# A change to a kernel

A Trainium2 kernel in Tile. Each change is traced through the code before it is run; then its result is given, and at the end why.

## The inputs

The reference program's inputs, by name, type and shape:

~~~text
x: float32 [4, 64, 64, 128]
L0_conv_in_proj_w: float32 [512, 128]
L0_conv_conv_w: float32 [256, 1, 3, 3]
L0_conv_conv_b: float32 [256]
L0_conv_x_proj_weight: float32 [4, 40, 256]
L0_conv_dt_projs_weight: float32 [4, 256, 8]
L0_conv_dt_projs_bias: float32 [4, 256]
L0_conv_A_logs: float32 [1024, 16]
L0_conv_Ds: float32 [1024]
L0_conv_out_norm_w: float32 [256]
L0_conv_out_norm_b: float32 [256]
L0_conv_out_proj_w: float32 [128, 256]
L1_conv_w1: float32 [128, 128, 16, 2]
L1_conv_w2: float32 [128, 128, 16, 2]
L1_conv_ff_w0: float32 [128, 512]
L1_conv_ff_b0: float32 [512]
L1_conv_ff_w1: float32 [512, 128]
L1_conv_ff_b1: float32 [128]
L1_conv_ln_g: float32 [128]
L1_conv_ln_b: float32 [128]
L2_conv_key_w: float32 [1, 16, 16, 9, 2]
L2_conv_key_skip_w: float32 [1, 16]
L2_conv_key_skip_b: float32 [16]
L2_conv_query_w: float32 [1, 16, 16, 9, 2]
L2_conv_query_skip_w: float32 [1, 16]
L2_conv_query_skip_b: float32 [16]
L2_conv_value_w: float32 [1, 16, 16, 9, 2]
L2_conv_value_skip_w: float32 [1, 16]
L2_conv_value_skip_b: float32 [16]
L2_conv_proj_w: float32 [16, 1, 32, 17, 2]
L2_conv_proj_skip_w: float32 [16, 1]
L2_conv_proj_skip_b: float32 [1]
L2_conv_norm1_g: float32 [1]
L2_conv_norm1_b: float32 [1]
L2_conv_attn_norm_g: float32 [1]
L2_conv_attn_norm_b: float32 [1]
L2_conv_norm2_g: float32 [1]
L2_conv_norm2_b: float32 [1]
L2_conv_mixer_w1: float32 [1, 1, 32, 17, 2]
L2_conv_mixer_skip_w1: float32 [1, 1]
L2_conv_mixer_skip_b1: float32 [1]
L2_conv_mixer_norm_g1: float32 [1]
L2_conv_mixer_norm_b1: float32 [1]
L2_conv_mixer_w2: float32 [1, 1, 32, 17, 2]
L2_conv_mixer_skip_w2: float32 [1, 1]
L2_conv_mixer_skip_b2: float32 [1]
L2_conv_mixer_norm_g2: float32 [1]
L2_conv_mixer_norm_b2: float32 [1]
L2_conv_mixer_out_g: float32 [1]
L2_conv_mixer_out_b: float32 [1]
L3_conv_qkv_w: float32 [384, 128]
L3_conv_qkv_b: float32 [384]
L3_conv_rpb: float32 [4, 13, 13]
L3_conv_proj_w: float32 [128, 128]
L3_conv_proj_b: float32 [128]
~~~

## The kernel

This version passes the check below. Parts that the changes do not touch are left out, as marked.

~~~python
import itertools
from contextlib import ExitStack
from copy import copy
import numpy as np
import concourse.bass as bass
import concourse.tile as tile
from concourse import mybir
from concourse.masks import make_identity
F32 = mybir.dt.float32
AF = mybir.ActivationFunctionType
ALU = mybir.AluOpType
AX = mybir.AxisListType
PSUM = bass.MemoryType.PSUM
P = 128
Q = 68
NB = 4
NT = 4096
DM = 128
NJ = NT // P
CH = 512
NCH = NT // CH
K4 = 4
WD = 32 * 129 * 16
NS = 16
DENSE = 6
class Shared:
    def __init__(self, tc, pool, A):
        nc = tc.nc
        self.nc, self.tc = nc, tc
        self.ident = pool.tile([P, P], F32, name="ident")
        make_identity(nc, self.ident)
        self.gmat = pool.tile([P, P], F32, name="gmat")
        nc.sync.dma_start(self.gmat, A["c_gmat"])
        self.eps5 = pool.tile([P, 1], F32, name="eps5")
        nc.vector.memset(self.eps5, 1e-5)
    def rstd(self, pool, var, shape, tag):
        r = pool.tile(shape, F32, name=tag)
        self.nc.scalar.activation(r, var, AF.Sqrt, bias=self.eps5[: shape[0]])
        self.nc.vector.reciprocal(r, r)
        return r
    def group_norm(self, src, psum, small, keep=None, tag="gt"):
        nc = self.nc
        st = small.tile([P, NCH, 6], F32, name="gn_st")
        for c in range(NCH):
            ps = psum.tile([P, CH], F32, name="gn_ps", tag=tag)
            for q in range(4):
                nc.tensor.transpose(ps[:, q * P : (q + 1) * P], src(4 * c + q), self.ident)
            nc.vector.bn_stats(st[:, c, :], ps)
            if keep is not None:
                nc.scalar.copy(keep[:, c * CH : (c + 1) * CH], ps)
        return self.group_scale(st, psum, small, tag)
    def group_scale(self, st, psum, small, tag, rstd=None):
        nc = self.nc
        mv = small.tile([P, 2], F32, name="gn_mv")
        nc.vector.bn_aggr(mv, st)
        g = psum.tile([P, 3], F32, name="gn_g", tag=tag)
        gm, gd, gv = g[:, 0:1], g[:, 1:2], g[:, 2:3]
        nc.tensor.matmul(gm, lhsT=self.gmat, rhs=mv[:, 0:1], start=True, stop=True)
        nc.vector.tensor_tensor(gd, mv[:, 0:1], gm, ALU.subtract)
        d = small.tile([P, 1], F32, name="gn_d")
        nc.vector.scalar_tensor_tensor(d, gd, gd, mv[:, 1:2], ALU.mult, ALU.add)
        nc.tensor.matmul(gv, lhsT=self.gmat, rhs=d, start=True, stop=True)
        s = (rstd or self.rstd)(small, gv, [P, 1], "gn_s")
        o = small.tile([P, 1], F32, name="gn_o")
        nc.vector.scalar_tensor_tensor(o, gm, -1.0, s, ALU.mult, ALU.mult)
        return s, o
def layer0(sh, A, x_in, x_out, scr, ahead):
    tc, nc = sh.tc, sh.nc
    with ExitStack() as ctx:
        pool = lambda name, bufs, **kw: ctx.enter_context(tc.tile_pool(name=name, bufs=bufs, **kw))
        wp = pool("l0w", 1)
        tmp = pool("l0tmp", 2)
        small = pool("l0small", 2)
# ... lines 74 to 97 left out
        def exp_rstd(pool, var, shape, tag):
            r = pool.tile(shape, F32, name=tag)
            nc.scalar.activation(r, var, AF.Ln, bias=sh.eps5[: shape[0]])
            nc.scalar.activation(r, r, AF.Exp, scale=-0.5)
# ... lines 102 to 104 left out
        A_neg = wp.tile([P, K4, 2, NS], F32, name="A_neg")
        nc.sync.dma_start(A_neg, A["A_logs"].rearrange("(k s p) n -> p k s n", k=K4, s=2))
        nc.scalar.activation(A_neg, A_neg, AF.Exp)
        nc.vector.tensor_scalar(A_neg, A_neg, -1.0, None, ALU.mult)
        D_sum = wp.tile([P, 2], F32, name="D_sum")
        nc.vector.tensor_reduce(D_sum, Ds.rearrange("p k s -> p s k"), AX.X, ALU.add)
        D_diag = wp.tile([P, 2, P], F32, name="D_diag")
        for s in range(2):
            nc.vector.tensor_scalar(D_diag[:, s, :], sh.ident, D_sum[:, s : s + 1], None, ALU.mult)
        taps = wp.tile([P, 2, 9, P], F32, name="taps")
        nc.sync.dma_start(taps, A["conv_rows"].partition_broadcast(P))
        for s in range(2):
# ... lines 117 to 123 stand in the diff
                    pm = bank("cv")
                dy, dx = divmod(t, 3)
                nc.tensor.matmul(
                    pm,
                    lhsT=taps[:, s, t, :],
                    rhs=xn[:, dy : dy + 8, dx : dx + 64],
# ... lines 130 to 136 stand in the diff
            later("act0", gather or by_columns, xo, scr(f"xw{b % 2}")[s], c, slots=10)
        def gates(b, c, v, bank, later, es=(None, None)):
            for s in range(2):
# ... lines 140 to 146 stand in the diff
            return xn
        def opening(bank, steps):
            pair = lambda name: tmp.tile([P, 2, CH], F32, name=name, tag="t4", bufs=4)
            waiting = {"dve": [], "act": []}
            def soon(place, f, *a, slots=1, **kw):
                if place == "dve" or f in gathers:
                    waiting[place[:3]].append(lambda: f(*a, **kw))
                else:
                    f(*a, **kw)
            now = lambda place, f, *a, slots=1, **kw: f(*a, **kw)
            wide = [None, None]
            def gather(xo, s, c):
                n = 4 if c < 4 else DENSE - 4
                first = c % 4 == 0
                if first:
# ... lines 162 to 165 left out
                if c % 4 == n - 1:
                    nc.sync.dma_start(
                        scr("xw0")[s].rearrange("p (w h) -> p w h", h=64)[:, :, 8 * c - 8 * n + 8 : 8 * c + 8],
                        t.rearrange("p h w -> p w h"),
                    )
            gathers = [lambda xo, dst, c, s=s: gather(xo, s, c) for s in range(2)]
            whole = lambda: tmp.tile([P, 2, CH, 4], F32, name="h", bufs=3).rearrange("p s t n -> p (s t n)")
            x = whole().rearrange("p (j d) -> p j d", d=DM)
            for c in range(NCH):
                nc.sync.dma_start(x[:, 4 * c : 4 * c + 4, :], tiles(x_in(0)[c * CH : (c + 1) * CH, :]))
            zeros = pair("zeros").rearrange("p s t -> p (s t)")[:, : WD // P]
            nc.vector.memset(zeros, 0.0)
            for name in ("W00", "W01", "W10", "W11"):
                for g in range(4):
                    nc.sync.dma_start(scr(name)[g].rearrange("(p f) -> p f", p=P), zeros)
            xt, v = whole(), whole()
            st = small.tile([P, NCH, 6], F32, name="gn_st")
            part = lambda t, c: t[:, c * CH : (c + 1) * CH]
            for c in range(NCH):
                pt = bank("gn_ps")
                for q in range(4):
                    nc.tensor.transpose(pt[:, q * P : (q + 1) * P], x[:, 4 * c + q, :], sh.ident)
                nc.vector.bn_stats(st[:, c, :], pt)
                nc.scalar.copy(part(xt, c), pt)
            s_, o_ = sh.group_scale(st, psm, small, "m", exp_rstd)
            grid = lambda t: t.rearrange("p (h w) -> p h w", w=64)
            xg, vg = grid(xt), grid(v)
            scaled = []
            def scale(c):
                nc.vector.tensor_scalar(part(xt, c), part(xt, c), s_, o_, ALU.mult, ALU.add)
                pv = bank("pv")
                nc.tensor.matmul(pv, lhsT=w_in[:, 1, :], rhs=part(xt, c), start=True, stop=True)
                nc.scalar.copy(part(v, c), pv)
            def padded(c):
                xn = rows()
                r0, r1 = max(8 * c - 1, 0), min(8 * c + 9, 64)
                for edge in ([0] if c == 0 else []) + ([9] if c == NCH - 1 else []):
                    nc.gpsimd.memset(xn[:, edge, :], 0.0)
                nc.gpsimd.tensor_copy(xn[:, r0 - 8 * c + 1 : r1 - 8 * c + 1, 1:65], xg[:, r0:r1])
                return xn
            def depthwise(c):
                both = pair("acc")
                acc = both[:, 0]
                ag = grid(acc)
                nc.vector.tensor_scalar(acc, part(v, c), dw[:, 4:5], None, ALU.mult)
                for t in (0, 1, 2, 3, 5, 6, 7, 8):
# ... lines 212 to 215 left out
                    src = vg[:, a + dy - 1 : z + dy - 1, w0 + dx - 1 : w1 + dx - 1]
                    nc.vector.scalar_tensor_tensor(out, src, dw[:, t : t + 1], out, ALU.mult, ALU.add)
                return both
            for c in range(2):
                scale(c)
            last = None
            for c in range(DENSE + 1):
                if c < DENSE:
                    if c + 2 < NCH:
                        scale(c + 2)
                    xn = padded(c)
                    pm = psy.tile([P, 2, 2 * P], F32, name=f"yT{c % 2}").rearrange("p r d -> p (r d)")
                    acc = depthwise(c)
                if last:
                    grown(0, c - 1, 0, last[0], soon, pair("e")[:, 0], gathers[0])
                    grown(0, c - 1, 1, last[1][:, 0], soon, last[1][:, 1], gathers[1])
# ... lines 232 to 238 stand in the diff
                    for f in waiting[place]:
                        f()
                    waiting[place].clear()
                for f in steps[c : c + 1]:
                    f()
            for c in range(DENSE + 2, NCH):
                nc.vector.tensor_scalar(part(xt, c), part(xt, c), s_, o_, ALU.mult, ALU.add)
            for c in range(DENSE, NCH):
                es = pair("e")
                for _ in gates(0, c, xg[:, 8 * c : 8 * c + 8], bank, now, (es[:, 0], es[:, 1])):
                    pass
            return [padded(c) for c in range(DENSE, NCH)]
# ... lines 251 to 301 stand in the diff
            def product():
                nc.vector.scalar_tensor_tensor(e, v, bias, e, ALU.add, ALU.mult)
                nc.sync.dma_start(dst, e)
            later("act0", nc.scalar.activation, e, v, AF.Exp, scale=-1.0, bias=minus)
            (log, a), (exp, b), c = wait
            later(log, nc.scalar.activation, e, e, AF.Ln, bias=1.0, slots=a)
            later(exp, nc.scalar.activation, e, e, AF.Exp, scale=-1.0, slots=b)
            later("dve", product, slots=c)
            return e
        def by_columns(xo, dst, c):
            xw = tmp.tile([P, 64, 8], F32, name="xw", tag="t2", bufs=4)
            nc.scalar.copy(xw.rearrange("p w h -> p h w"), xo.rearrange("p (h w) -> p h w", w=64))
            nc.sync.dma_start(dst.rearrange("p (w h) -> p w h", h=64)[:, :, 8 * c : 8 * c + 8], xw)
        kept = []
        def after(b, st, later, bands):
            for c in bands:
                yield "l"
                rows = slice(c * CH, (c + 1) * CH)
                if kept:
                    y = kept.pop()
                else:
                    y = tmp.tile([P, 4, 2 * P], F32, name="yf", tag="t4", bufs=4)
                    nc.sync.dma_start(y, tiles(scr(f"y2{b % 2}")[rows, :]))
                z = tmp.tile([P, 2, CH], F32, name="zf", tag="t4", bufs=4)
                nc.sync.dma_start(z, scr(f"z{b % 3}")[:, :, rows].rearrange("s p t -> p s t"))
                mv = small.tile([P, 4, 2], F32, name="ln_mv")
                for q in range(4):
                    nc.vector.bn_aggr(mv[:, q, :], st[:, 4 * c + q])
# ... lines 330 to 339 stand in the diff
                    pt = spare("pg")
                    for q in range(4):
                        nc.tensor.transpose(pt[:, q * P : (q + 1) * P], y[:, q, s * P : (s + 1) * P], sh.ident)
                    norm = dict(scale=on_w[:, s : s + 1], bias=on_b[:, s : s + 1])
                    later("act0", nc.scalar.activation, yg[:, s, :], pt, AF.Identity, **norm)
                yield "f"
                xr = tmp.tile([P, 4, DM], F32, name="xr", tag="t2", bufs=4)
                nc.sync.dma_start(xr, tiles(x_in(b)[rows, :]))
                if b < NB - 1:
                    yield "g"
                nc.gpsimd.tensor_tensor(yg, yg, z, ALU.mult)
                yield "m"
                op = spare("op").rearrange("p (q d) -> p q d", q=4)
                for q in range(4):
                    for s in range(2):
                        nc.tensor.matmul(
# ... lines 356 to 363 stand in the diff
            eng.dma_start(tiles(x_out(b)[rows, :]), xr)
        def fetch(b, k, c):
            u = tmp.tile([P, 2, CH], F32, name="u")
            pc = NCH - 1 - c if k >= 2 else c
            nc.sync.dma_start(
                u, scr(f"xw{b % 2}" if k % 2 else f"xr{b % 2}")[:, :, pc * CH : (pc + 1) * CH].rearrange("s p t -> p s t")
            )
            return u, (u[:, :, ::-1] if k >= 2 else u)
        def inputs(k, c, u, par, spare):
            bd, Wd = scr(f"B{(NCH * k + c) % 3}"), scr(f"W{k // 2}{par}")
            delta = tmp.tile([P, 2, CH], F32, name="delta")
            du = tmp.tile([P, 2, CH], F32, name="du")
            bank = {}
            outer = spare if spare is any_bank else free_bank
            def project():
                bank["x"] = outer("xd_ps")[0:48, :]
                for s in range(2):
                    nc.tensor.matmul(bank["x"], lhsT=w_x[:, s, k, :], rhs=u[:, s, :], start=(s == 0), stop=(s == 1))
            def rows():
                nc.scalar.copy(xd[0:24, :], bank["x"][0:24, :])
                nc.sync.dma_start(bd, xd[8:24, :])
            def blocks():
                Ct = tmp.tile([48, 32, 16], F32, name="Ct", bufs=1)[32:48]
                nc.scalar.copy(Ct, bank["x"][32:48, :].rearrange("n (a t) -> n t a", t=32))
# ... lines 388 to 391 left out
            def step(s):
                bank[s] = spare("dp")
                nc.tensor.matmul(bank[s], lhsT=w_dt[:, k, s * P : (s + 1) * P], rhs=xd, start=True, stop=True)
            def grown(s):
                nc.scalar.activation(delta[:, s, :], bank[s], AF.Exp)
            def logged(s):
                nc.scalar.activation(delta[:, s, :], delta[:, s, :], AF.Ln, bias=1.0)
            def limited(s):
                nc.vector.scalar_tensor_tensor(delta[:, s, :], delta[:, s, :], 88.0, bank[s], ALU.min, ALU.max)
            def weigh(s):
                nc.gpsimd.tensor_tensor(du[:, s, :], delta[:, s, :], u[:, s, :], ALU.mult)
            do = dict(x=project, xc=rows, cc=blocks)
            for s in range(2):
                for name, f in dict(d=step, e=grown, l=logged, m=limited, du=weigh).items():
# ... lines 406 to 411 left out
        spare = lambda name: psm.tile([P, CH], F32, name=name, tag="m")
        free_bank = lambda name: psy.tile([P, 2, 2 * P], F32, name=f"yT{int(first_out)}").rearrange("p r d -> p (r d)")
        ring = [0]
        def any_bank(name):
            ring[0] += 1
            return spare(name) if ring[0] % 4 == 0 else psx.tile([P, CH], F32, name=name, tag="x")
        orders = [(0, 1, 3, 2)] + [(1, 3, 0, 2)] * (NB - 1)
        units = [(b, k, c) for b in range(NB) for k in orders[b] for c in range(NCH)]
# ... lines 420 to 438 left out
        def transposed():
            nonlocal copied
            todo, copied = copied, None
            pt = None
            if queue:
# ... lines 444 to 446 left out
                pt = ps.tile([P, 4, 2, P], F32, name="pt")
                for j in range(4):
                    t0 = q * P + j * 32
                    for s in range(2):
                        nc.tensor.transpose(
                            pt[:, j, s, :], G["h"][:, s, t0 : t0 + 32, :].rearrange("p t n -> p (t n)"), sh.ident
# ... lines 453 to 457 left out
            if pt is not None:
                hT = tmp.tile([P, 4, 2 * P], F32, name="hT")
                copied = G, q, hT
                return lambda: nc.scalar.copy(hT, pt.rearrange("p j s d -> p j (s d)"))
            return lambda: None
        def products(G, q, hT):
# ... lines 464 to 493 left out
            if G["g"] == 3 and q % 2:
# ... lines 495 to 500 left out
                if k == 2:
                    for r in range(2):
                        nc.vector.bn_stats(U["st"][:, 4 * U["pc"] + 2 * e + r, 0, :], y[:, 2 * e + r, :])
                if q == 3 and U["last"]:
                    kept.append(y)
                elif q == 3:
                    nc.sync.dma_start(U["dst"](k), y)
        order = {mybir.EngineType.PE, mybir.EngineType.Activation, mybir.EngineType.DVE, mybir.EngineType.Pool}
        sides = []
        taken = 0
        TABLE = {
            (6, "pe"): ("x",),
            (7, "act1"): ("xc", "cc"),
            (7, "pe"): ("d0",),
            (8, "act0"): ("e0",),
            (8, "act2"): ("l0",),
            (9, "dve"): ("m0",),
            (9, "pe"): ("d1",),
            (10, "act0"): ("e1",),
            (10, "act2"): ("l1",),
            (11, "dve"): ("m1",),
            (10, "pool"): ("du0",),
            (12, "pool"): ("du1",),
        }
        SIDE = dict(
# ... lines 526 to 538 stand in the diff
            todo.setdefault((slot + slots, place), []).append(lambda: f(*a, **kw))
        def flush(place, at=None):
# ... lines 541 to 560 stand in the diff
                pc = NCH - 1 - c if rev else c
                dst = lambda n, pc=pc, b=b: tiles(scr(f"y2{b % 2}" if n == 2 else f"y{n}")[pc * CH : (pc + 1) * CH, :])
                delta, du = ready
                if c == 0:
                    state = small.tile([P, 2, NS], F32, name="state")
                    nc.gpsimd.memset(state, 0.0)
                unit = dict(last=i == len(units) - 1, k=k, pos=pos, rev=rev, pc=pc, u=u, yT=[None, None], started=set(), st=ln_st, dst=dst)
                Ws = unit["Ws"] = {}
                do = None
                def steps(n, place):
                    if do is not None:
                        for name in TABLE.get((n, place), ()):
                            do[name]()
                if len(units) - 12 <= i < len(units) - 8:
                    load_part(nc, ahead["x"], x_out(0), i - len(units) + 12)
                for n in range(NS):
                    slot = NS * i + n
                    g, q = divmod(n, 4)
                    if q == 0:
# ... lines 580 to 585 left out
                        G = dict(unit=unit, g=g, h=h, q=0)
                    dB = tmp.tile([P, 2, CH], F32, name="dB", bufs=3)
                    nc.gpsimd.tensor_tensor(dB, du, B_now[:, q : q + 1, :].to_broadcast([P, 2, CH]), ALU.mult)
                    flush("dve")
                    steps(n, "dve")
                    for s in range(2):
                        dA = psx.tile([P, CH], F32, name="dA", tag="x")
                        nc.scalar.activation(dA, delta[:, s, :], AF.Exp, scale=A_neg[:, k, s, n : n + 1])
# ... lines 594 to 598 left out
                    copy = transposed() if slot >= LAG else (lambda: None)
                    copy()
                    steps(n, "act2")
                    flush("act2")
# ... lines 603 to 605 left out
                    if q == 3:
                        queue.append(G)
                        if c < NCH - 1:
                            nc.sync.dma_start(state[:, :, 4 * g : 4 * g + 4], h[:, :, CH - 1, :])
                    if i + 1 < len(units):
                        if n == 1:
                            u_next, v_next = fetch(*units[i + 1])
                            do, ready_next, bd_next, Wd_next = inputs(*units[i + 1][1:], v_next, (i + 1) % 2, spare)
                    steps(n, "pe")
                    steps(n, "pool")
                    if n == 10:
                        y = unit["y"] = tmp.tile([P, 4, 2 * P], F32, name="y", tag="t4", bufs=4)
                        if pos > 0:
                            prior = orders[b][pos - 1]
                            if (k - prior) % 2:
                                src = scr(f"y{prior}").rearrange("(w q r) d -> r w q d", w=64, r=2)
                                for r in range(2):
                                    nc.sync.dma_start(y[64 * r : 64 * r + 64], src[r, :, 4 * pc : 4 * pc + 4, :])
                            else:
# ... lines 625 to 635 stand in the diff
                            d.step()
                    sides = [d for d in sides if d.need]
                if i + 1 < len(units):
                    u, bd, Wd, ready = u_next, bd_next, Wd_next, ready_next
                if i % per == per - 1:
                    slot += 1
                    if b + 1 < NB:
                        for d in sides:
                            d.finish(flush_all)
                    if b + 1 < NB:
                        sides = [Side(after(b, ln_st, later, range(NCH)), 8 * 7, NS * (i + 1) + 8, (28 if b + 2 < NB else 22) * NS)]
                elif b == NB - 1 and i % per == 3 * per // 4:
                    done = [NS * (i + 1 + n) + 8 for n in range(NCH)]
                    sides.append(Side(after(b, ln_st, later, range(NCH - 1, -1, -1)), 8 * 6, done[0], 1, done))
            st = ahead["pool"].tile([P, NCH, 6], F32, name="gn_st")
            counted = iter(range(NCH))
            def count():
                for c in itertools.islice(counted, 1):
                    pt = psx.tile([P, CH], F32, name="gn_ps", tag="x")
                    for q in range(4):
                        nc.tensor.transpose(pt[:, q * P : (q + 1) * P], ahead["x"][:, 4 * c + q, :], sh.ident)
                    nc.vector.bn_stats(st[:, c, :], pt)
            while queue or copied:
                copy = transposed()
                count()
                copy()
            for c in range(NCH):
                count()
            ahead["norm"] = sh.group_scale(st, psx, ahead["pool"], "x", exp_rstd)
# ... lines 665 to 673 stand in the diff
        return self.need == "c" and self.run % 9 > 0
    def due(self, slot):
        wait = self.need == "l" and self.loads and slot < self.loads[0]
        return not wait and slot >= self.free_at and self.done * self.slots <= (slot - self.first) * self.count
    def step(self):
        if self.need == "l" and self.loads:
            self.loads.pop(0)
        self.done += 1
        self.run = self.run + 1 if self.need == "c" else 0
        self.need = next(self.pieces, None)
    def finish(self, flush):
        while self.need:
            flush()
            self.step()
        flush()
def layer1_weights(sh, A, wp, wq):
# ... lines 690 to 702 left out
    w["rows"] = wq.tile([P, 3, P], F32, name="rows1")
    nc.scalar.dma_start(w["rows"], A["l1_rows"].partition_broadcast(P))
# ... lines 705 to 707 left out
def layer1_spectrum(sh, w, pools, x_dram, x, norm, out):
    nc = sh.nc
    big, tmp, small, ps = pools["big"], pools["tmp"], pools["small"], pools["ps"]
    if norm is None:
        st = small.tile([P, NCH, 6], F32, name="gn_st")
        for c in range(NCH):
            pt = ps.tile([P, CH], F32, name="gn_ps", tag="a")
            for q in range(4):
                nc.tensor.transpose(pt[:, q * P : (q + 1) * P], x[:, 4 * c + q, :], sh.ident)
            nc.vector.bn_stats(st[:, c, :], pt)
            yield
        norm = sh.group_scale(st, ps, small, "a")
        yield
    s_, o_ = norm
    o8 = small.tile([P, 1], F32, name="o8")
    nc.vector.tensor_scalar(o8, o_, 8.0, None, ALU.mult)
# ... lines 724 to 726 left out
    for axis in range(2):
# ... lines 728 to 732 left out
        for g in range(NJ // 4):
# ... lines 734 to 736 left out
            nc.scalar.activation(
                U.rearrange("p c m l -> p (c m) l")[:, :, 8 * g : 8 * g + 8],
                pu.rearrange("p (l k) -> p k l", l=8),
                AF.Identity,
                scale=s_,
# ... lines 742 to 744 left out
        if axis == 0:
            out["xa"] = tmp.tile([P, NJ, DM], F32, name="xa")
# ... lines 747 to 759 left out
        for g in range(4):
            pt = ps.tile([P, 4, P], F32, name="pt", tag="a")
            for q in range(4):
                l0 = 4 * (4 * g + q)
                nc.tensor.transpose(pt[:, q, :], G[:, l0 : l0 + 4].rearrange("p l m c -> p (l m c)"), sh.ident)
            GT = tmp.tile([P, 4, P], F32, name="GT1", bufs=2)
            nc.scalar.copy(GT, pt)
# ... lines 767 to 785 left out
def layer1_feed(sh, w, pools, x, hT, x_out, last):
    nc = sh.nc
    big, small, ps = pools["big"], pools["small"], pools["ps"]
    def first(c):
        h1 = big.tile([P, 4, CH], F32, name="h1", bufs=2)
        for f in range(4):
            pf = ps.tile([P, CH], F32, name="pf", tag="a")
            nc.tensor.matmul(pf, lhsT=w["ff0"][:, f, :], rhs=hT[:, c * CH : (c + 1) * CH], start=True, stop=True)
            nc.scalar.activation(h1[:, f, :], pf, AF.Relu, bias=w["b0"][:, f : f + 1])
        return h1
    h1_next = first(0)
    for c in range(NCH):
        h1 = h1_next
        if c + 1 < NCH:
            h1_next = first(c + 1)
        yield
        po = ps.tile([P, 4, DM], F32, name="po", tag="b")
# ... lines 803 to 807 left out
        row = lambda n: w["rows"][:, n, :].unsqueeze(1).to_broadcast([P, 4, DM])
        h2 = big.tile([P, 4, DM], F32, name="h2", bufs=2)
        nc.vector.tensor_tensor(h2, po, row(0), ALU.add)
        st = small.tile([P, 4, 6], F32, name="ln_st")
        mv = small.tile([P, 4, 2], F32, name="ln_mv")
        for q in range(4):
            nc.vector.bn_stats(st[:, q, :], h2[:, q, :])
            nc.vector.bn_aggr(mv[:, q, :], st[:, q, :])
        r = sh.rstd(small, mv[:, :, 1], [P, 4], "ln_r")
        for q in range(4):
            nc.vector.tensor_scalar(
                h2[:, q, :], h2[:, q, :], mv[:, q, 0:1], r[:, q : q + 1], ALU.subtract, ALU.mult
# ... lines 820 to 834 left out
def layer1(sh, A, x_in, x_out, l2w, wt, ahead):
    tc, nc = sh.tc, sh.nc
    with ExitStack() as ctx:
# ... lines 838 to 841 left out
        pools |= {"small": pool("l1small", 2), "ps": pool("l1ps", 4, space=PSUM)}
        hT = pools["tmp"].tile([P, NT], F32, name="hT")
        w = layer1_weights(sh, A, pools["tmp"], pools["big"])
        engines = {mybir.EngineType.SP}
        x, norm, fed = ahead["x"], ahead["norm"], iter(())
        setup = iter(())
        with tc.manual_schedule(engines=engines):
            for b in range(NB + 1):
                out = dict(b=b, hT=hT if b == 0 else None)
                if b < NB:
                    spectrum = layer1_spectrum(sh, w, pools, x_in(b), x, norm, out)
                    pieces = 32 + 9 * (norm is None)
                else:
                    spectrum, pieces = iter(()), 0
                turns = 2 * NCH if b > 0 else 1
                for n in range(turns):
                    next(fed, None)
                    for _ in range(pieces * n // turns, pieces * (n + 1) // turns):
                        next(spectrum)
                        next(setup, None)
                for _ in itertools.chain(spectrum, fed):
# ... lines 863 to 865 left out
                if b == 1:
                    ahead["close"]()
# ... lines 868 to 870 left out
                if b + 1 < NB:
                    x, norm = pools["big"].tile([P, NJ, DM], F32, name="x1", bufs=2), None
                    load_image(nc, x, x_in(b + 1))
            for _ in setup:
                pass
        return w2
def layer2_weights(sh, A, wp, setup, ps, wt, w):
    nc = sh.nc
    def load(name, shape, src, pool=wp, eng=nc.sync):
        w[name] = pool.tile(shape, F32, name=name)
        eng.dma_start(w[name], src)
        return w[name]
    load("an", [P, P], A["c_an2"])
# ... lines 884 to 891 left out
    rows = load("rows16", [P, 6, 16], A["l2_rows"].partition_broadcast(P), setup)
# ... lines 893 to 978 left out
class Pace:
    def __init__(self, nc):
        self.nc, self.free, self.t, self.first, self.aside = nc, {}, 0.0, None, False
# ... lines 982 to 993 left out
        self.free[name] = end
        if self.aside:
            return
        self.first = self.first or name
# ... lines 998 to 1009 left out
    def in_turn(self, works, together):
        works, active, now = iter(works), [], 0.0
        while True:
# ... lines 1013 to 1021 left out
            done = next(a[2], None)
# ... lines 1023 to 1031 left out
def layer2_image(sh, w, pools, x_in, x_out, scr, wt, parity, beside):
    nc = sh.nc
    big, tmp, small, ps = pools
# ... lines 1035 to 1048 left out
    def token_stats(src, st=None):
# ... lines 1050 to 1055 left out
        pm = held([P, 2, NJ], "in_pm")
# ... lines 1057 to 1071 left out
        nc.scalar.activation(sc, var, AF.Sqrt, bias=sh.eps5)
# ... lines 1073 to 1090 left out
    def dft_y(src, scale=None, then=None):
# ... lines 1092 to 1140 left out
    def at(t, u, g0):
# ... lines 1142 to 1152 left out
    s_, o_ = sh.group_scale(gst, ps, small, "a")
# ... lines 1154 to 1160 left out
    st = own([P, NJ, 6], "in_st")
    def scaled(g):
        if g % 2 == 0:
            return
        n = g // 2
        c = C4[n]
        xc = xg[:, c, :]
        eng = nc.vector if n in (2, 3) else nc.gpsimd
        nc.aside = n not in (2, 3)
        eng.tensor_tensor(xc, xc, so[:, 0:1, :].to_broadcast([P, 8, DM]), ALU.mult)
        eng.tensor_tensor(xc, xc, so[:, 1:2, :].to_broadcast([P, 8, DM]), ALU.add)
        rows = slice(1024 * n, 1024 * n + 1024)
        nc.sync.dma_start(scr_x[rows, :].rearrange("(j p) d -> p j d", p=P), xc)
        nc.aside = False
        if n > 0:
            counted(st, xg, range(8 * n - 8, 8 * n))
# ... lines 1177 to 1238 left out
    for v, r0, r1 in ((1, 0, 8), (2, 8, 9), (0, 9, 16), (3, 16, 17), (0, 17, 24), (1, 24, 32), (None, 0, 0)):
# ... lines 1240 to 1263 left out
    for n, (t1, t2) in enumerate(((0, 1), (1, 0), (2, 3))):
# ... lines 1265 to 1376 left out
    st = own([P, NJ, 6], "in_st")
# ... lines 1378 to 1397 left out
    def spectral(src, mix, beside=()):
# ... lines 1399 to 1415 left out
        st = own([P, NJ, 6], "in_st")
# ... lines 1417 to 1437 left out
    sp, st = yield from spectral(z, w["mix1"], residual())
# ... lines 1439 to 1461 left out
    def grown():
        for n, c in enumerate(C4):
            nc.gpsimd.tensor_scalar(m[:, c, :], m[:, c, :], scal(10), None, ALU.mult)
            yield
    sp, st = yield from spectral(m, w["mix2"], grown())
# ... lines 1467 to 1469 left out
    st = own([P, NJ, 6], "in_st")
# ... lines 1471 to 1481 left out
    for n, c in enumerate(C4):
        rows = slice(1024 * n, 1024 * n + 1024)
# ... lines 1484 to 1493 left out
def layer2(sh, w, wp, x_in, x_out, scr, wt):
    tc, nc = sh.tc, sh.nc
    with ExitStack() as ctx:
# ... lines 1497 to 1506 left out
        tmp, small, big = pool("l2tmp", 1), pool("l2small", 1), pool("l2big", 1)
# ... lines 1508 to 1511 left out
        free = [0, 1]
# ... lines 1513 to 1519 left out
def layer3(sh, A, x_in, out, v_pads):
    tc, nc = sh.tc, sh.nc
    tt = nc.vector.tensor_tensor
    with ExitStack() as ctx:
# ... lines 1524 to 1526 left out
        for name, shape, src in (
            ("qkv", [P, 3 * P], A["qkv_w"]),
            ("qkv_b", [P, 3], A["qkv_b"]),
            ("v_b", [P, P], A["v_b"].partition_broadcast(P)),
            ("rpb", [P, 2, 196], A["rpb"]),
            ("proj", [P, P], A["proj_w"]),
# ... lines 1533 to 1536 left out
        scale = 32**-0.5
# ... lines 1538 to 1549 left out
        big, tmp, small = pool("l3big", 2), pool("l3tmp", 2), pool("l3small", 4)
# ... lines 1551 to 1554 left out
        def front(b):
            ring = itertools.count()
            def bank(name):
                if b == 0 and next(ring) % 3:
                    return psS.tile([P, 2, CH], F32, name="ps3")[:, 0, :]
                return psM.tile([P, CH], F32, name=name, tag="m")
            x = big.tile([P, NJ, DM], F32, name="x3")
            load_image(nc, x, x_in(b))
            xn = big.tile([P, NT], F32, name="xn3")
# ... lines 1564 to 1573 left out
            s_, o_ = sh.group_scale(st, psM, small, "m")
# ... lines 1575 to 1579 left out
            for c in range(NCH):
# ... lines 1581 to 1591 left out
                rows = v_pads[b % 2][3 + 8 * c : 11 + 8 * c, 3:67, :].rearrange("(q r) c d -> r c q d", r=2)
# ... lines 1593 to 1595 left out
            for c in range(NCH):
# ... lines 1597 to 1600 left out
                nc.scalar.activation(
# ... lines 1602 to 1604 left out
                    bias=w["qkv_b"][:, 1:2],
                )
                yield
        def queries(b, by):
# ... lines 1609 to 1613 left out
            nc.scalar.activation(
# ... lines 1615 to 1617 left out
                bias=qb,
                scale=scale,
            )
            V = tmp.tile([98, 8, 2, P], F32, name="V3", bufs=3)
            for bx in range(8):
                for half in range(2):
                    r0 = 8 * by + 7 * half
                    nc.sync.dma_start(V[:, bx, half, :], v_pads[b % 2][r0 : r0 + 7, 8 * bx : 8 * bx + 14, :])
            return q, V
        def transpose(U, e, copy):
            pt = psT.tile([98, 2, 2, P], F32, name="pt3")
            for half in range(2):
                for hp in range(2):
                    nc.tensor.transpose(pt[:, half, hp, :], U["S"][:, e, hp, 98 * half : 98 * half + 98], sh.ident)
            U["PT"][e] = tmp.tile([98, 2, 2, P], F32, name="PT3", bufs=4)
            copy(U["PT"][e], pt)
# ... lines 1634 to 1649 left out
        later = []
        pieces = iter(())
        with tc.manual_schedule(engines=engines):
            for _ in front(0):
                pass
            rows = {0: queries(0, 0)}
            for s in range(NU + 6):
# ... lines 1657 to 1688 left out
                if s < NU:
# ... lines 1690 to 1698 left out
                    units[s] = dict(S=S, mx=mx, V=V, PT=[None, None])
                for f in later:
                    f()
                later = []
                if s - 5 in units:
# ... lines 1704 to 1719 left out
                    if o2 == 3:
# ... lines 1721 to 1724 left out
                        later.append(lambda a=(ob, oy, OT): project(*a))
                if p == 7 and b + 1 < NB and s < NU:
                    pieces = front(b + 1)
                if b2 == 2 and p < 30 and s < NU:
                    rows[s // 4 + 1] = queries(b, by + 1)
                next(pieces, None)
                if p == 31 and b + 1 < NB:
                    for _ in pieces:
                        pass
                    rows[s // 4 + 1] = queries(b + 1, 0)
                rows.pop(s // 4 - 1, None)
            for f in later:
                f()
def network(tc, A, out):
    nc = tc.nc
    with ExitStack() as ctx:
        const = ctx.enter_context(tc.tile_pool(name="const", bufs=1))
        dram = ctx.enter_context(tc.tile_pool(name="dram", bufs=1, space=bass.MemoryType.DRAM))
        sh = Shared(tc, const, A)
        x1, x2, x3 = ([dram.tile([NT, DM], F32, name=f"x{n}_{b}") for b in range(NB)] for n in (1, 2, 3))
        scr = [dram.tile([NT, DM], F32, name=f"scr{n}") for n in range(4)]
# ... lines 1746 to 1749 left out
        l0 |= {f"B{n}": dram.tile([NS, CH], F32, name=f"l0_B{n}") for n in range(3)}
        early = ExitStack()
        pool = early.enter_context(tc.tile_pool(name="l1x", bufs=1, side="right"))
        ahead = dict(pool=pool, x=pool.tile([P, NJ, DM], F32, name="x1"), close=early.close)
        layer0(sh, A, lambda b: A["x"][b], lambda b: x1[b], l0.__getitem__, ahead)
        l2w = ctx.enter_context(tc.tile_pool(name="l2w", bufs=1, reuse_waits="tile"))
        w2 = layer1(sh, A, lambda b: x1[b], lambda b: x2[b], l2w, wt, ahead)
        layer2(sh, w2, l2w, lambda b: x2[b], lambda b: x3[b], lambda n: scr[n], wt)
        v_pads = [dram.tile([70, 70, DM], F32, name=f"l3_v{n}") for n in range(2)]
        layer3(sh, A, lambda b: x3[b], lambda b: out[b], v_pads)
def constants():
# ... lines 1761 to 1765 left out
    c["c_sy1"] = np.kron(np.eye(4), np.stack([np.cos(a) * al, -np.sin(a) * al], 2).reshape(64, 32).T)
# ... lines 1767 to 1772 left out
    for blk, part in enumerate((0, 1, 1, 0)):
        quad[0, :, blk] = (cs, -sn)[part][:, :17]
        quad[1, :, blk] = (-sn, -cs)[part][:, :17]
    c["c_quad"] = quad.reshape(2, 128, Q)
# ... lines 1777 to 1791 left out
    c["c_sy2"] = sy.reshape(Q, 256)
# ... lines 1793 to 1803 left out
    c["c_qcol"] = qc.reshape(Q, 8)
# ... lines 1805 to 1816 left out
def lay_out(i):
# ... lines 1818 to 1820 left out
    col = lambda v: v.reshape(-1, P).T
    a["l0_cols"] = cat(
        [
# ... lines 1824 to 1827 left out
            i["L0_conv_conv_w"].reshape(2, P, 9)[1],
# ... lines 1829 to 1834 left out
    a["dt_bias"] = i["L0_conv_dt_projs_bias"].reshape(1, K4, 2 * P)
    a["A_logs"] = i["L0_conv_A_logs"]
    a["out_proj"] = i["L0_conv_out_proj_w"].T
    a["conv_rows"] = i["L0_conv_conv_w"].reshape(2, P, 9).transpose(0, 2, 1)
# ... lines 1839 to 1844 left out
    a["l2_scal"] = cat(
        [
            L2[k].reshape(1)
# ... lines 1848 to 1854 left out
    a["l2_rows"] = np.stack(
        [
            L2[k].reshape(-1).repeat(1 if L2[k].size == 16 else 16)
# ... lines 1858 to 1860 left out
    def quad(blocks):
        q = np.zeros((4, 17) + blocks[0].shape[1:], np.float32)
        for n, v in enumerate(blocks):
            q[n, : len(v)] = v
        return q.reshape((Q,) + q.shape[2:])
# ... lines 1866 to 1880 left out
    for n0, key in ((0, "query"), (5, "key")):
        wt = L2[f"{key}_w"][0].transpose(1, 2, 0, 3)
        sw, sb = L2[f"{key}_skip_w"][0], L2[f"{key}_skip_b"]
        for part in range(2):
            qk[:, 0:2, n0 + 2 * part] = wt[:, 1:, :, part].reshape(P, 1, 16)
# ... lines 1886 to 1895 left out
        else:
            qk[64, 2, 5:7] = sb
    a["l2_qk"] = qk
    a["qkv_w"] = i["L3_conv_qkv_w"].T
    a["qkv_b"] = col(i["L3_conv_qkv_b"])
    a["v_b"] = i["L3_conv_qkv_b"][2 * P :]
    rpb = np.full((2, 2, 8, 8, 14, 14), -1e30, np.float32)
    for r in range(8):
        for c in range(8):
            rpb[:, :, r, c, r : r + 7, c : c + 7] = i["L3_conv_rpb"].reshape(2, 2, 13, 13)[:, :, 3:10, 3:10]
    a["rpb"] = rpb.transpose(1, 2, 3, 0, 4, 5).reshape(P, 2, 196)
# ... lines 1907 to 1912 stand in the diff
    from concourse.bass_utils import run_bass_kernel_spmd
    nc = bacc.Bacc("TRN2", target_bir_lowering=False, num_devices=1)
    arrays, A = {}, {}
    for name, a in {**constants(), **lay_out({k: np.asarray(v) for k, v in inputs.items()})}.items():
        arrays[f"in_{name}"] = a
        A[name] = nc.dram_tensor(f"in_{name}", a.shape, mybir.dt.from_np(a.dtype), kind="ExternalInput").ap()
    out = nc.dram_tensor("out", (4, NT, DM), F32, kind="ExternalOutput").ap()
    with tile.TileContext(nc) as tc:
        network(tc, A, out)
    r = run_bass_kernel_spmd(nc, [arrays], core_ids=[0])
    return r.results[0]["out"].reshape(4, 64, 64, DM)
~~~

## The check

Each version is built for the chip and then run in the instruction-level simulator with its race detector on. The run must end, and the outputs must be finite and agree with the reference within bounds. A version can fail by a data race, a semaphore race, a deadlock, NaN or inf, wrong values, a read of memory that it has not written, or a refusal by the build. The simulator fills memory that was never written with NaN and refuses most reads of bytes that still belong to an earlier tile. Tile gives a tile its slot at its first write; tiles of one tag take their slots in the order in which the code first writes them, while other ready work may be reordered; a deadlock over slots is found when the kernel is built.

## Change 1, to the kernel above

~~~diff
--- before.py
+++ after.py
@@ -117,7 +117,7 @@
             tap = taps[:, s]
             nc.vector.tensor_tensor(tap, tap, w_in[:, s : s + 1, :].to_broadcast([P, 9, P]), ALU.mult)
         tiles = lambda ap: ap.rearrange("(q p) d -> p q d", p=P)
-        def conv(xn, s, bank):
+        def conv(xn, s, bank, out):
             for t in range(9):
                 yield "c"
                 if t == 0:
@@ -130,7 +130,7 @@
                     start=(t == 0),
                     stop=(t == 8),
                 )
-            return pm
+            out.append(pm)
         def grown(b, c, s, pm, later, e=None, gather=None):
             bias = conv_b[:, s : s + 1], conv_nb[:, s : s + 1]
             xo = silu(pm, *bias, scr(f"xr{b % 2}")[s, :, c * CH : (c + 1) * CH], later, (("act0", 2), ("act0", 3), 4), e)
@@ -140,7 +140,7 @@
                 yield "z"
                 zp = bank("zp")
                 nc.tensor.matmul(zp, lhsT=w_in[:, 2 + s, :], rhs=v, start=True, stop=True)
-                silu(zp, 0.0, 0.0, scr(f"z{b % 3}")[s, :, c * CH : (c + 1) * CH], later, (("act1", 1), ("act2", 1), 2), es[s])
+                silu(zp, 0.0, 0.0, scr(f"z{b % 3}")[s, :, c * CH : (c + 1) * CH], later, (("act0", 2), ("act0", 3), 4), es[s])
         def rows():
             xn = tmp.tile([P, 10, 66], F32, name="xn", bufs=3)
             nc.gpsimd.memset(xn[:, :, 0:66:65], 0.0)
@@ -232,7 +232,7 @@
                 if c < DENSE:
                     for _ in gates(0, c, xg[:, 8 * c : 8 * c + 8], bank, soon):
                         pass
-                    for _ in conv(xn, 0, lambda name: pm):
+                    for _ in conv(xn, 0, lambda name: pm, []):
                         pass
                     last = pm, acc
                 for place in ("dve", "act"):
@@ -251,51 +251,40 @@
         def rest(tiles, bank, later):
             for c, xn in enumerate(tiles, DENSE):
                 for s in range(2):
-                    pm = yield from conv(xn, s, bank)
-                    grown(0, c, s, pm, later)
+                    yield from conv(xn, s, bank, out := [])
+                    grown(0, c, s, out[0], later)
         def before(b, bank, later):
             st = small.tile([P, NCH, 6], F32, name="gn_st")
             for c in range(NCH):
                 yield "l"
-                t = tmp.tile([P, 4, DM], F32, name="xs", tag="t2", bufs=4)
-                nc.sync.dma_start(t, tiles(x_in(b)[c * CH : (c + 1) * CH, :]))
-                yield "m"
-                pt = bank("gn_ps")
-                for q in range(4):
-                    nc.tensor.transpose(pt[:, q * P : (q + 1) * P], t[:, q, :], sh.ident)
-                later("dve", lambda c=c, pt=pt: nc.vector.bn_stats(st[:, c, :], pt))
+                t = tmp.tile([P, CH], F32, name="xs", tag="t2", bufs=4)
+                nc.sync.dma_start(t.rearrange("p (h w) -> p h w", w=64), A["x_t"][b, :, 8 * c + 1 : 8 * c + 9, 1:65])
+                yield "s"
+                later("dve", nc.vector.bn_stats, st[:, c, :], t)
             yield "m"
             s_, o_ = sh.group_scale(st, psm, small, "m", exp_rstd)
-            xn, ahead = None, rows()
-            nc.gpsimd.memset(ahead[:, 0, :], 0.0)
-            for c in range(NCH + 1):
-                behind, xn = xn, ahead
-                if c < NCH:
-                    yield "l"
-                    t = tmp.tile([P, 4, DM], F32, name="xt", tag="t2", bufs=4)
-                    nc.sync.dma_start(t, tiles(x_in(b)[c * CH : (c + 1) * CH, :]))
-                    if c < NCH - 1:
-                        ahead = rows()
-                    else:
-                        nc.gpsimd.memset(xn[:, 9, :], 0.0)
-                    yield "x"
-                    pt = bank("x_ps")
-                    for q in range(4):
-                        nc.tensor.transpose(pt[:, q * P : (q + 1) * P], t[:, q, :], sh.ident)
-                    grid = pt.rearrange("p (h w) -> p h w", w=64)
-                    parts = [(xn[:, 1:9, 1:65], grid)]
-                    if c > 0:
-                        parts.append((behind[:, 9:10, 1:65], grid[:, 0:1]))
-                    if c < NCH - 1:
-                        parts.append((ahead[:, 0:1, 1:65], grid[:, 7:8]))
-                    for dst, src in parts:
-                        later("dve", nc.vector.tensor_scalar, dst, src, s_, o_, ALU.mult, ALU.add)
-                    yield from gates(b, c, xn[:, 1:9, 1:65], bank, later)
-                if c == 0:
-                    continue
+            def load(c):
+                xn = tmp.tile([P, 10, 66], F32, name="xn", bufs=3)
+                nc.sync.dma_start(xn, A["x_t"][b, :, 8 * c : 8 * c + 10, :])
+                return xn
+            def scaled(xn, c, r0, r1):
+                inner = xn[:, max(r0, int(c == 0)) : min(r1, 10 - int(c == NCH - 1)), 1:65]
+                nc.scalar.activation(inner, inner, AF.Identity, scale=s_, bias=o_)
+            yield "l"
+            ahead = load(0)
+            yield "x"
+            later("act2", scaled, ahead, 0, 0, 10)
+            for c in range(NCH):
+                xn = ahead
+                yield from gates(b, c, xn[:, 1:9, 1:65], bank, later)
                 for s in range(2):
-                    pm = yield from conv(behind, s, bank)
-                    grown(b, c - 1, s, pm, later)
+                    for t, piece in enumerate(conv(xn, s, bank, out := [])):
+                        yield piece
+                        if c < NCH - 1 and (s, t) == (0, 0):
+                            ahead = load(c + 1)
+                        if c < NCH - 1 and s == 1 and t == 1:
+                            later("act2", scaled, ahead, c + 1, 0, 10)
+                    grown(b, c, s, out[0], later)
         def silu(v, bias, minus, dst, later, wait, e=None):
             if e is None:
                 e = tmp.tile([P, CH], F32, name="e", tag="t2", bufs=4)
@@ -330,10 +319,13 @@
                 rs = small.tile([P, 4], F32, name="ln_r")
                 later("act1", nc.scalar.activation, rs, mv[:, :, 1], AF.Ln, bias=sh.eps5)
                 yield "n"
-                nb = spare("nb")[:, 0:4]
+                nb = small.tile([P, 4], F32, name="nb")
                 nc.scalar.activation(nb, rs, AF.Exp, scale=-0.5)
+                mb = small.tile([P, 4], F32, name="mb")
+                later("dve", nc.vector.scalar_tensor_tensor, mb, mv[:, :, 0], -1.0, nb, ALU.mult, ALU.mult)
                 for q in range(4):
-                    later("dve", normed, y[:, q, :], mv[:, q, 0:1], nb[:, q : q + 1])
+                    norm = dict(scale=nb[:, q : q + 1], bias=mb[:, q : q + 1])
+                    later("act2", nc.scalar.activation, y[:, q, :], y[:, q, :], AF.Identity, slots=1 + q // 1, **norm)
                 yg = tmp.tile([P, 2, CH], F32, name="yg", bufs=2)
                 for s in range(2):
                     yield "m"
@@ -356,8 +348,6 @@
                             op[:, q, :], lhsT=yg[:, s, q * P : (q + 1) * P], rhs=w_out[:, s, :], start=(s == 0), stop=(s == 1)
                         )
                 later("dve", residual, b, rows, xr, op, slots=2)
-        def normed(y, mean, factor):
-            nc.vector.scalar_tensor_tensor(y, y, mean, factor.to_broadcast([P, 2 * P]), ALU.subtract, ALU.mult)
         def residual(b, rows, xr, op):
             nc.vector.tensor_tensor(xr, xr, op, ALU.add)
             eng = nc.scalar if b == NB - 1 and rows.start <= CH else nc.sync
@@ -526,13 +516,14 @@
             m={0, 1, 2, 4, 5, 11, 12, 13, 14, 15},
             x={0, 1, 4, 5, 11, 12, 13, 14, 15},
             n={0, 1, 2, 3, 4, 11, 12, 14, 15},
-            z={0, 1, 2, 3, 4, 11, 12, 13, 14, 15},
+            z={13, 1},
             c={11},
             g={7},
+            s={11, 12, 13, 14, 15, 0, 1, 2, 3},
             f=(),
             l=(),
         )
-        SPACE = dict(m=1, x=1, n=1, z=2, c=3, g=0)
+        SPACE = dict(m=1, x=1, n=1, z=4, c=3, g=0)
         todo = {}
         slot = 0
         def later(place, f, *a, slots=1, **kw):
@@ -541,20 +532,20 @@
             for f in todo.pop((slot if at is None else at, place), ()):
                 f()
         def flush_all():
-            for at in range(slot, slot + 6):
+            for at in range(slot, slot + 12):
                 for place in ("dve", "act0", "act1", "act2"):
                     flush(place, at)
         with tc.manual_schedule(engines=order):
             idle = lambda: None
             left = opening(any_bank, [idle, fetched, idle, begun, grown_steps, readied])
             u, ready, bd, Wd, Bb = (got[n] for n in ("u", "ready", "bd", "Wd", "Bb"))
-            sides.append(Side(rest(left, spare, later), 18 * len(left), 0, 2 * NS * len(left)))
+            sides.append(Side(rest(left, spare, later), 18 * len(left), 0, 2 * NS * len(left), taps=True))
             for i, (b, k, c) in enumerate(units):
                 if i % per == 0:
                     ln_st = small.tile([P, NJ, 1, 6], F32, name="ln_st")
-                    first = len(left) if b == 0 else 0
+                    first = 0
                     if b + 1 < NB:
-                        sides.insert(len(sides) if b == 0 else 0, Side(before(b + 1, spare, later), 17 + 8 * 22, NS * (i + first), (28 - first) * NS))
+                        sides.insert(len(sides) if b == 0 else 0, Side(before(b + 1, spare, later), 19 + 8 * 20, NS * (i + first), (27 - first) * NS, taps=True))
                 first_out = i > 0 and rev
                 rev = k >= 2
                 pos = orders[b].index(k)
@@ -625,11 +616,16 @@
                                 nc.sync.dma_start(y, dst(prior))
                     inside = [d for d in sides if d.inside]
                     free = not inside and slot >= taken
-                    for d in inside or [d for d in sides if free and n in SIDE[d.need] and d.due(slot)][:1]:
+                    for d in inside or [d for d in sides if free and d.need not in ("n", "s") and n in SIDE[d.need] and d.due(slot)][:1]:
                         taken = slot + SPACE[d.need]
                         d.free_at = slot + 1
                         d.step()
                     for d in sides:
+                        if d.need == "s" and n in SIDE["s"] and d.due(slot):
+                            d.step()
+                        if d.need == "n" and n in SIDE["n"] and d.due(slot) and (inside or not any(o.taps for o in sides)):
+                            d.free_at = slot + 4
+                            d.step()
                         if d.need in ("f", "l") and d.due(slot):
                             if d.need == "l":
                                 d.free_at = slot + 3
@@ -665,9 +661,9 @@
             for d in sides:
                 d.finish(flush_all)
 class Side:
-    def __init__(self, pieces, count, first, slots, loads=()):
+    def __init__(self, pieces, count, first, slots, loads=(), taps=False):
         self.pieces, self.count, self.first, self.slots, self.loads = pieces, count, first, slots, list(loads)
-        self.done, self.run, self.free_at = 0, 0, first
+        self.done, self.run, self.free_at, self.taps = 0, 0, first, taps
         self.need = next(pieces)
     @property
     def inside(self):
@@ -1907,6 +1903,7 @@
     a["proj_w"] = i["L3_conv_proj_w"].T
     a["proj_b"] = i["L3_conv_proj_b"]
     a["x"] = i["x"].reshape(4, NT, DM)
+    a["x_t"] = np.pad(i["x"].reshape(4, 64, 64, DM).transpose(0, 3, 1, 2), ((0, 0), (0, 0), (1, 1), (1, 1)))
     return {k: np.ascontiguousarray(v) for k, v in a.items()}
 def kernel(**inputs):
     import concourse.bacc as bacc
~~~

### Trace

1. The hunks, in order.
- `conv` gains `out` and appends `pm` (psm bank, tag "m").
- z `silu` waits change from act1/act2/2 to act0+2, act0+3, dve+4.
- The opening passes `[]`; `rest` uses `out := []`.
- `before`: stats come from `x_t` through "xs" (tag t2). Each padded band is loaded by DMA into "xn" (3 bufs) and scaled in place on ACT. The PE transposes and PSUM banks `gn_ps`, `x_ps` go.
- `after`: `nb` moves from PSUM to `small`, new `mb`; normalising moves from DVE to ACT.
- `normed` is removed.
- `SIDE`/`SPACE`: z at {13, 1} with 4, new "s". `flush_all` covers 12 slots.
- `Side` gains `taps`; counts change. The selector steps "n" and "s" in the second loop.
- New input `x_t`.

2. Python forms. `conv(xn, s, bank, out := [])` is a legal positional walrus. The ninth resume runs t=8 and then `out.append(pm)`, so `out[0]` exists when `grown` runs. In `before`, the nested loop yields nine pieces, so `run % 9` still marks the inside of a conv. The opening discards its list and uses its own `pm`. No caller of `normed` is printed after the change.

3. Is `x_t` the right data? It is [4, 128, 66, 66], zero padded, channel on the partition. Band c takes padded rows 8c to 8c+9, which are image rows 8c-1 to 8c+8, so `xn[:, 1:9, 1:65]` is the band. `scaled` covers rows 1..9 at c=0, 0..9 at c=3 and 0..8 at c=7, columns 1..64. The image border stays zero, as the old memsets made it, and inner halo rows are scaled once in each tile. The DMA writes all 660 elements, so nothing unwritten is read. Stats use rows 8c+1..8c+8, columns 1..64: 512 values, as before.

4. Are the deferred stats traced before `group_scale`? The "s" step at slot X puts `bn_stats` at X+1 on "dve". The next need is "m", possible from X+1 in the main loop, and `flush("dve")` runs earlier in that slot. The "l" step sets `free_at` to slot+3, so "s" comes later. Order holds.

5. Is `scaled` traced before its readers? For c=0, the "x" step at slot X defers it to act2 at X+1. "z" can step at X+1 earliest, and `flush("act2")` precedes the side steps. For c+1, the load is traced in the first step of s=0 and `scaled` is queued at s=1, t=1; seven conv steps follow before the next "z". In `finish`, a flush precedes each step. RAW edges therefore come out right.

6. Three "xn" slots. In image 0 the second of the two `left` tiles is live until `rest` ends. `rest` starts convs at slots 11, 27, 43, 59 and ends at 67. `before(1)` gets its "m" only after that, at n=11, slot 75, so `load(0)` is at 76. Later only `xn` and `ahead` are live. No cycle over slots.

7. Does the longer z hold collide in tag "m"? z at n=13 is last read by `product` at +4, n=1; the next z is allocated after that slot's dve flush. z at n=1 is read out at n=5, before `d0` at n=7. A conv begins at n=11 after `m1` was flushed, ends at n=3, and its product is at n=7 on dve, ahead of `steps(n, "pe")`. `taken` reaches n=6, where no psm piece is listed. The bank count stands in left-out lines, but these holds do not overlap.

8. The remaining overlap: `after` may put "op" at n=12, with its residual at dve of n=14, while z steps at 13. PE then waits for that residual, which needs only `op` and `xr`, both issued earlier. It sits in the early dve flush of slot 14, and PE work of slot 13 precedes the z matmul. DVE needs no later PE instruction in the printed lines, so this is a stall, not a cycle.

9. Does `before(b+1)` finish before image b+1 reads `xw`? Its order begins with k=1, and `fetch` is traced at n=1 of the last unit: slot 31*16+1 = 497, relative. `by_columns` runs 10 slots after the last conv step, so that step must be by 487.

10. Image 0 by hand: load 76, x 79, z 81 and 93, convs 107..115 and 123..131. Band 1 has z at 141 and 145, convs 155 and 171: a period of 48. Band 7 ends at 131 + 336 = 467, its columns at 477. The pace, 432/179 = 2.41 slots per piece, asks 2.41*170 = 410 for the last conv, which starts at 459, so it does not delay it. Met with 20 slots over.

11. Images 1 and 2: `before` is first in `sides`. m at 44, l 45, x 48, z 49 and 61, convs 75 and 91..99. Band 7 ends at 99 + 336 = 435, columns at 445. An `after` piece with "m" takes one slot and delays no z or conv. The piece count, 8+8+1+1+1 = 19 plus 8*20, matches `19 + 8 * 20`.

12. `after`. "l" at X queues the Ln into `rs` at X+1, and "n" comes at X+3 or later. `nb` is written at once, `mb` on dve at +1, before act2 of the same slot. The four Identity calls run at +1 to +4 with `scale=nb`, `bias=mb`, giving y*r - mean*r, the old value. `free_at = slot + 4` holds the transposes until after that slot's act2 flush. The operands are [P, 1] SBUF columns, which the Trainium skill's ScalarE page allows as per-partition pointers. The Vector op reads SBUF only. `mb` and `nb` cost a few dozen bytes.

13. Can "n" starve under the `taps` gate? While `before` lives, n=12..15 and 0..3 inside any conv qualify; afterwards the gate opens. What is left at an image's end is drained by `finish`. There the widest deferral is 10, and `range(slot, slot + 12)` covers it in ascending slot order.

14. Tag t2, four buffers: in the stats phase, at most two "xs", one "e" and one "xw". Later "xw", "xr" and two z "e" tiles; the first z "e" goes to its DMA at +4, and the second is written from +5. Waits there are on DMAs already issued.

15. DRAM reuse: `before(2)` writes xr0/xw0 in image 1, after image 0's fetches are traced; `z{b % 3}` written in image 2 is z0, read by `after(0)`, drained in image 1. WAR edges are drawn by the framework.

16. Forecast. No fault was found. The riskiest new access is the early read of `xw` at slot 497, closed by the last `by_columns` at 477; next is the in-place `scaled`, closed by `flush("act2")` before the side steps. A slot cycle through left-out lines remains the residual doubt. The version is expected to pass.

Verdict before the run: it passes the check (chance of passing: 77 in 100).

### Result

The version passed the check. It also gave the right result on a Trainium2 chip.

## Why change 1 passed

A near version produced NaN or inf:

~~~text
NonfiniteError: l0_xw1_94 has 8192 nan elements, 6.25%
~~~

From that version to this one:

~~~diff
--- before.py
+++ after.py
@@ -258,11 +258,8 @@
             for c in range(NCH):
                 yield "l"
-                t = tmp.tile([P, 4, DM], F32, name="xs", tag="t2", bufs=4)
-                nc.sync.dma_start(t, tiles(x_in(b)[c * CH : (c + 1) * CH, :]))
-                yield "m"
-                pt = bank("gn_ps")
-                for q in range(4):
-                    nc.tensor.transpose(pt[:, q * P : (q + 1) * P], t[:, q, :], sh.ident)
-                later("dve", lambda c=c, pt=pt: nc.vector.bn_stats(st[:, c, :], pt))
+                t = tmp.tile([P, CH], F32, name="xs", tag="t2", bufs=4)
+                nc.sync.dma_start(t.rearrange("p (h w) -> p h w", w=64), A["x_t"][b, :, 8 * c + 1 : 8 * c + 9, 1:65])
+                yield "s"
+                later("dve", nc.vector.bn_stats, st[:, c, :], t)
             yield "m"
             s_, o_ = sh.group_scale(st, psm, small, "m", exp_rstd)
@@ -523,4 +520,5 @@
             c={11},
             g={7},
+            s={11, 12, 13, 14, 15, 0, 1, 2, 3},
             f=(),
             l=(),
@@ -535,5 +533,5 @@
                 f()
         def flush_all():
-            for at in range(slot, slot + 6):
+            for at in range(slot, slot + 12):
                 for place in ("dve", "act0", "act1", "act2"):
                     flush(place, at)
@@ -546,5 +544,5 @@
                 if i % per == 0:
                     ln_st = small.tile([P, NJ, 1, 6], F32, name="ln_st")
-                    first = len(left) if b == 0 else 0
+                    first = 0
                     if b + 1 < NB:
                         sides.insert(len(sides) if b == 0 else 0, Side(before(b + 1, spare, later), 19 + 8 * 20, NS * (i + first), (27 - first) * NS, taps=True))
@@ -619,9 +617,11 @@
                     inside = [d for d in sides if d.inside]
                     free = not inside and slot >= taken
-                    for d in inside or [d for d in sides if free and d.need != "n" and n in SIDE[d.need] and d.due(slot)][:1]:
+                    for d in inside or [d for d in sides if free and d.need not in ("n", "s") and n in SIDE[d.need] and d.due(slot)][:1]:
                         taken = slot + SPACE[d.need]
                         d.free_at = slot + 1
                         d.step()
                     for d in sides:
+                        if d.need == "s" and n in SIDE["s"] and d.due(slot):
+                            d.step()
                         if d.need == "n" and n in SIDE["n"] and d.due(slot) and (inside or not any(o.taps for o in sides)):
                             d.free_at = slot + 4
~~~

The easiest break was the deadline on `xw1`. `fetch` for image 1 is traced at n=1 of unit 31, slot 16*31+1 = 497, and reads whatever the code has written to `xw1` by then. The last `by_columns` is queued ten slots after the last conv step.

In this version the statistics are "s" pieces, which step outside the `free` choice from slot 0. They are done before `rest` ends at 67, so only the "m" for `group_scale` waits until 75. Band 7's convs then end at 451 and 467, and their columns are written at 461 and 477.

In the near version each statistic is an "m" needing a free slot. The conv blocks and their `taken` leave only n=6..10 free between convs, which is not in `SIDE["m"]`. By hand the eight fall at 75 to 111, `group_scale` at 112, and the last two convs end at 483 and 499. Their columns come at 493 and 509, so the second misses 497.

The message fits: 8192 is 6.25% of 131072, one `[P, 2, CH]` fetch, and 8192 = 128*8*8 is one s and one 8-row band in it. The slots are recounted from the code; the message names only the buffer and the share. The rule, that a fetch traced before a write gets no data from it, comes from the code's order.

The trace in hindsight. The forecast was right. Steps 9 and 10 decided it: 497 against 477, and the recount gives the same figures. Step 13 is false in "n=12..15 and 0..3 inside any conv qualify": `SIDE["n"]` lacks 13, so 12, 14, 15 and 0..3 qualify; the finding stands. Step 7 left the "m" bank count, and step 16 the slot cycle, to left-out lines; the pass settles the cycle at build, and the chip run shows the right result.

To carry over. When background work is paced by slot rules and its DRAM output is fetched at a fixed slot, count the slot of the last write, including its deferral, against the slot where the first fetch is traced.
